# A change to a kernel

A Trainium2 kernel in Tile. Each change is traced through the code before it is run; then its result is given, and at the end why.

## The inputs

From the reference program:

~~~python
kernel_name = 'mk_decoder_postln_d2_seqx_r8_e9dd71'
~~~

The reference program's inputs, by name, type and shape:

~~~text
x: float32 [4, 256, 256]
ctx_1024: float32 [4, 256, 128]
fside_BxSx2_0: float32 [4, 256, 2]
L0_attn_Wq: float32 [256, 1024]
L0_attn_Wk: float32 [256, 1024]
L0_attn_Wv: float32 [256, 2048]
L0_attn_Wg: float32 [256, 2048]
L0_attn_Ws: float32 [256, 1024]
L0_attn_Wo: float32 [2048, 256]
L0_attn_g_norm_weight: float32 [128]
L0_xattn_in_proj_w: float32 [256, 128]
L0_xattn_conv_w: float32 [256, 4]
L0_xattn_conv_b: float32 [256]
L0_xattn_x_proj_w: float32 [40, 256]
L0_xattn_dt_proj_w: float32 [256, 8]
L0_xattn_dt_proj_b: float32 [256]
L0_xattn_A_log: float32 [256, 16]
L0_xattn_D: float32 [256]
L0_ffn_w_router: float32 [64, 256]
L0_ffn_wg: float32 [64, 256, 176]
L0_ffn_wv: float32 [64, 256, 176]
L0_ffn_wo: float32 [64, 176, 256]
L0_ffn_swg: float32 [256, 176]
L0_ffn_swv: float32 [256, 176]
L0_ffn_swo: float32 [176, 256]
L1_attn_wq: float32 [256, 256]
L1_attn_bq: float32 [256]
L1_attn_wk: float32 [256, 256]
L1_attn_bk: float32 [256]
L1_attn_wv: float32 [256, 256]
L1_attn_bv: float32 [256]
L1_attn_wo: float32 [256, 256]
L1_attn_bo: float32 [256]
L1_xattn_Wq: float32 [256, 256]
L1_xattn_Wkv: float32 [128, 512]
L1_xattn_Wout: float32 [256, 256]
L1_xattn_bout: float32 [256]
L1_ffn_c_fc: float32 [256, 1024]
L1_ffn_c_proj: float32 [256, 1024]
~~~

## The kernel

This version passes the check below. Parts that the changes do not touch are left out, as marked.

~~~python
from contextlib import ExitStack
import numpy as np
import concourse.bass as bass
import concourse.tile as tile
from concourse import mybir
from concourse._compat import with_exitstack
F32 = mybir.dt.float32
AF = mybir.ActivationFunctionType
ALU = mybir.AluOpType
AX = mybir.AxisListType
PSUM = bass.MemoryType.PSUM
P = 128
B, S, D = 4, 256, 256
NT = B * S // P
KD = D // P
EPS = 1e-5
MAGIC = 12582912.0
DX = D + 8
C_ID, C_MASK, C_BLK, C_IND, C_EXP, C_END = 0, 128, 512, 640, 648, 777
def constants():
    c = np.zeros((P, C_END), np.float32)
    i = np.arange(P)
    tri = (i[:, None] <= i[None, :]).astype(np.float32)
    c[:, C_ID:C_ID + P] = np.eye(P, dtype=np.float32)
    c[:, C_MASK:C_MASK + 128] = tri
    c[:, C_MASK + 128:C_MASK + 256] = 1.0
    c[:, C_MASK + 256:C_MASK + 384] = tri
    c[:, C_BLK:C_BLK + P] = i[:, None] // 16 == i[None, :] // 16
    c[:, C_IND:C_IND + 8] = i[:, None] // 16 == np.arange(8)[None, :]
    c[:, C_EXP:C_EXP + 64] = np.arange(64)
    c[:, C_EXP + 64:C_EXP + 128] = np.arange(64) * P
    c[:, C_EXP + 128] = i
    return c
class Net:
    def __init__(self, ctx, tc, a, out):
        self.tc, self.nc, self.a, self.out = tc, tc.nc, a, out
        nc = self.nc
        self.cpool = ctx.enter_context(tc.tile_pool(name="const", bufs=1))
# ... lines 39 to 67 stand in the diff
            self.nc.vector.tensor_copy(out, in_)
        else:
            self.nc.scalar.copy(out, in_)
    def mm(self, out, pairs):
        n = len(pairs)
        for i, (l, r) in enumerate(pairs):
            self.nc.tensor.matmul(out, lhsT=l, rhs=r, start=i == 0, stop=i == n - 1)
    def layernorm(self, ts, res):
        mv = self.ln_moments(res)
        self.ln_apply(ts, res, mv, self.ln_root(mv, len(ts)))
    def ln_moments(self, res):
        st = self.small.tile([P, 8, 6], F32, name="ln_st")
        mv = self.small.tile([P, 8, 2], F32, name="ln_mv")
        for i, r in enumerate(res):
            self.nc.vector.bn_stats(st[:, i, :], r)
            self.nc.vector.bn_aggr(mv[:, i, :], st[:, i, :])
        return mv
    def ln_root(self, mv, n):
        rs = self.small.tile([P, 8], F32, name="ln_rs")
        self.nc.scalar.activation(rs[:, :n], mv[:, :n, 1], AF.Sqrt, bias=self.eps)
        return rs
    def ln_apply(self, ts, res, mv, rs):
        n = len(ts)
        self.nc.vector.reciprocal(rs[:, :n], rs[:, :n])
        for i, t in enumerate(ts):
            self.nc.vector.tensor_scalar(
                self.x[t], res[i], mv[:, i, 0:1], rs[:, i:i + 1], ALU.subtract, ALU.mult
            )
    def transpose_x(self, b, pool, tag):
        nc = self.nc
        ps = pool.tile([P, KD, 2, P], F32, tag=tag, name=f"xtp{b}")
        for k in range(KD):
# ... lines 100 to 110 stand in the diff
        self.nc.sync.dma_start(out=t, in_=src.partition_broadcast(P))
        return t
    def l0_attn(self):
        nc, tc, a = self.nc, self.tc, self.a
        DK, DV, M, HH = 64, 128, 64, 8
        NS, DC, DR = 16, 4, 8
        NR, N2 = DR + 2 * NS, 2 * S
        tok = [slice(t * P, (t + 1) * P) for t in range(2)]
        with ExitStack() as ctx:
            wp = ctx.enter_context(tc.tile_pool(name="w0", bufs=1))
            p1 = ctx.enter_context(tc.tile_pool(name="a1", bufs=1))
            p2 = ctx.enter_context(tc.tile_pool(name="a2", bufs=2))
# ... lines 123 to 128 stand in the diff
                for n in names:
                    src, cols = a["L0_attn_W" + n], {"s": 512, "q": 512, "k": 512, "v": 1024, "g": 1024}.get(n)
# ... lines 131 to 140 stand in the diff
            def bank(name, shape=(512,)):
                return ps_g.tile([P, *shape], F32, tag="g", name=name)
            def slots(b, w, E, t):
# ... lines 144 to 164 stand in the diff
                    for z in range(2):
                        r = slice(z * 64, z * 64 + 64)
                        self.mm(ps[z][:, cs], [(lT[r, j, i], rT[r, j, t])])
                sb = [p2.tile([P, 384], F32, name="at", bufs=6) for _ in range(2)]
                for z in range(2):
                    nc.vector.tensor_mul(sb[z], ps[z], self.mask)
                return sb
            def over_i(out0, out1, m, rhs):
                self.mm(out0, [(m[:, 0:128], rhs(0))])
# ... lines 174 to 183 stand in the diff
                    nc.scalar.copy(xp[:, :, DC - 1:], ps)
                    acc = du[hf][c].rearrange("p (b s) -> p b s", s=S)
# ... lines 186 to 221 stand in the diff
                    st["bcs"][q] = bc
# ... lines 223 to 229 stand in the diff
                    row(q)
                    dA = pw.tile([P, N2], F32, name="dA", bufs=6)
                    nc.scalar.activation(dA, delta[hf][c], AF.Exp, scale=Am[:, c, n:n + 1])
                    if c == 0:
                        st["hs"][q] = pw.tile([P, 2, N2], F32, name="h", bufs=5)
                    nc.gpsimd.tensor_mul(st["hs"][q][:, c, :], du[hf][c], st["bcs"][q][:, 0, :])
                    nc.gpsimd.memset(dA.rearrange("p (b s) -> p b s", s=S)[:, :, 0:1], 0.0)
                    st["dAs"][i] = dA
                    st["given"] += 1
            def sums(lag):
                while len(st["sums"]) > lag:
                    hf, h = st["sums"].pop(0)
                    nc.gpsimd.dma_start(out=yssm[hf], in_=h, accum_op=ALU.add)
            def take(k):
                for _ in range(k):
                    i = st["done"]
                    if i == st["given"]:
                        return
                    hf, n, c = order[i]
                    q = i // 2
                    h = st["hs"][q][:, c, :]
                    nc.vector.tensor_tensor_scan(h, st["dAs"][i], h, 0.0, ALU.mult, ALU.add)
                    nc.vector.tensor_mul(h, h, st["bcs"][q][:, 1, :])
                    st["done"] += 1
                    if c:
                        st["sums"].append((hf, st["hs"][q]))
                        sums(1 if q + 1 < 2 * NS else 0)
                        row(q + 3)
            def gate_silu(b):
                gs = []
                for c in range(2):
                    g = p2.tile([P, S], F32, name="gz")
                    nc.scalar.activation(g, self.x[2 * b + c], AF.Silu)
                    gs.append(g)
                return gs
            def gate_mul(b, gs):
                assert st["done"] >= 2 * NS * (b // 2 + 1) + 2 * (b < 2)
                for c in range(2):
                    y = yssm[b // 2][:, c, b % 2 * S:b % 2 * S + S]
                    nc.vector.tensor_mul(y, y, gs[c])
            def gate_turn(b):
                ps = bank("yT", (2, D))
                for t in range(2):
                    for c in range(2):
                        l0 = b % 2 * S + t * P
                        nc.tensor.transpose(ps[:, t, c * P:(c + 1) * P], yssm[b // 2][:, c, l0:l0 + P], self.ident)
                res = []
                for t in range(2):
                    r = p2.tile([P, D], F32, tag="gz", name="res_s")
                    nc.vector.tensor_add(r, self.x[2 * b + t], ps[:, t, :])
                    res.append(r)
                return res, self.ln_moments(res)
            def gate_end(b, res, mv, rs):
                self.ln_apply([2 * b, 2 * b + 1], res, mv, rs)
                ps = bank("xtp", (KD, 2, P))
                for k in range(KD):
                    for j in range(2):
# ... lines 287 to 327 stand in the diff
                    es.append(e)
                ET = p1.tile([P, 4, S], F32, name="ET")
                for j in range(0, 4, 2):
                    ps = bank("et", (2, 2, P))
                    for i in range(2):
                        for t in range(2):
                            nc.tensor.transpose(ps[:, i, t, :], E[:, t, (j + i) * P:(j + i + 1) * P], self.ident)
                    nc.scalar.copy(ET[:, j:j + 2, :].rearrange("p j s -> p (j s)"), ps.rearrange("p i t s -> p (i t s)"))
                for t in range(2):
                    m = self.small.tile([P, HH], F32, name="mx")
                    nc.vector.tensor_reduce(m, es[t], AX.X, ALU.max)
                    nc.vector.tensor_sub(es[t], es[t], m.unsqueeze(2).to_broadcast([P, HH, M]))
                v, gs = (p1.tile([P, 2, HH * DV], F32, name=nm) for nm in ("v", "gs"))
                def values(t, c):
                    ps = bank("vg")
                    self.mm(ps, [(self.xT[b][:, k, tok[t]], w["v"][:, k, c * 512:c * 512 + 512]) for k in range(KD)])
                    nc.scalar.copy(v[:, t, c * 512:(c + 1) * 512], ps)
                def gates(t, c):
# ... lines 346 to 376 stand in the diff
                wts = [causal(ET, rT, j) for j in range(2)]
                def read(j):
                    for z in range(2):
                        h = 2 * j + z
# ... lines 381 to 432 stand in the diff
                        for i in range(4):
                            nc.tensor.transpose(ps[:, i, :], gs[:, t, (j + i) * DV:(j + i + 1) * DV], self.ident)
                        dst = ogT[:, j:j + 4, tok[t]]
                        if j:
                            nc.vector.tensor_scalar(dst, ps, gnw, None, ALU.mult)
                        else:
# ... lines 439 to 446 stand in the diff
                    self.mm(ps, [(ogT[:, h, tok[t]], w["o"][:, h, :]) for h in range(HH)])
                    r = p2.tile([P, D], F32, name="res") if hf else self.x[2 * b + t]
                    nc.vector.tensor_add(r, self.x[2 * b + t], ps)
                    res.append(r)
                gated = None
                if hf:
# ... lines 453 to 461 stand in the diff
    def l0_ffn(self, wpool):
        nc, tc, a = self.nc, self.tc, self.a
        NE, K, F, G = 64, 6, 176, 4
        FH = F // 2
        NOV, MAXOV = 4, self.MAXOV
        U32 = mybir.dt.uint32
        with ExitStack() as ctx:
            p1 = ctx.enter_context(tc.tile_pool(name="m1", bufs=1))
            p2 = ctx.enter_context(tc.tile_pool(name="m2", bufs=2))
            p3 = ctx.enter_context(tc.tile_pool(name="m3", bufs=3))
            pg = ctx.enter_context(tc.tile_pool(name="mg", bufs=2))
            ps_g = ctx.enter_context(tc.tile_pool(name="m_g", bufs=2, space=PSUM))
            ps_t = ctx.enter_context(tc.tile_pool(name="m_t", bufs=2, space=PSUM))
            ps_o = ctx.enter_context(tc.tile_pool(name="m_o", bufs=2, space=PSUM))
            wr, swg, swv, swo = (self.w[n] for n in ("wr", "swg", "swv", "swo"))
            xs, ys = self.xs, self.ys
# ... lines 478 to 480 left out
            def over_tiles(v):
                return v.unsqueeze(1).to_broadcast([P, NT, NE])
            xp = p1.tile([P, NT, DX], F32, name="xp")
            for t in range(NT):
                nc.scalar.copy(
                    xp[:, t, 0:D].rearrange("p (k j) -> p k j", k=KD), self.x[t].rearrange("p (j k) -> p k j", k=KD)
                )
                nc.gpsimd.tensor_scalar(xp[:, t, D + 6:DX], iota_p.to_broadcast([P, 2]), float(t * P), 6.0, ALU.add, ALU.mult)
            own = p1.tile([P, NE + NOV], F32, name="own")
            nc.gpsimd.tensor_scalar(own[:, 0:NE], e_base, iota_p, 1.0, ALU.add, ALU.add)
            nc.gpsimd.tensor_scalar(own[:, NE:], e_base[:, 0:NOV], own[:, NE - 1:NE], float(P), ALU.add, ALU.add)
            sc, cw, eq, pre, key = (p1.tile([P, NT, NE], F32, name=n) for n in ("sc", "cw", "eq", "pre", "key"))
            sel = p1.tile([P, NT + 1, NE], F32, name="sel")
            selc = p1.tile([P, NT + 1, NE], F32, name="selc")
            ps = ps_t.tile([P, NT, NE], F32, tag="t", name="lg")
            for t in range(NT):
                sl = slice((t % 2) * P, (t % 2) * P + P)
                self.mm(ps[:, t, :], [(self.xT[t // 2][:, k, sl], wr[:, k, :]) for k in range(KD)])
            mx = self.small.tile([P, NT], F32, name="rmx")
            nc.vector.tensor_reduce(mx, ps, AX.X, ALU.max)
            nc.vector.tensor_sub(sc, ps, mx.unsqueeze(2).to_broadcast([P, NT, NE]))
            nc.scalar.activation(sc, sc, AF.Exp)
            nc.vector.tensor_reduce(mx, sc, AX.X, ALU.add)
            nc.vector.reciprocal(mx, mx)
            nc.vector.tensor_mul(sc, sc, mx.unsqueeze(2).to_broadcast([P, NT, NE]))
            m8 = self.small.tile([P, NT, 8], F32, name="m8")
            for t in range(NT):
                nc.vector.max(m8[:, t, :], sc[:, t, :])
            s = sel[:, 0:NT, :]
            last = m8[:, :, K - 1:K].to_broadcast([P, NT, NE])
            nc.vector.tensor_tensor(s, sc, last, ALU.is_gt)
            nc.vector.tensor_tensor(eq, sc, last, ALU.is_equal)
            nc.vector.tensor_reduce(mx, s, AX.X, ALU.add)
# ... lines 514 to 524 left out
            n_e, more, upto, past = (p1.tile([P, NE], F32, name=n) for n in ("n_e", "more", "upto", "past"))
# ... lines 526 to 559 left out
                at = p2.tile([P, 2], U32, name="at")
# ... lines 561 to 568 left out
            def give(y, xg, key):
                n = xg.shape[1]
                f = p2.tile([P, G, K], F32, name="cmp")
                r = p2.tile([P, G], F32, name="cmp_n")
                to = p3.tile([P, G], U32, name="to")
                nc.vector.tensor_tensor(f[:, 0:n], xg[:, :, D:D + K], key.unsqueeze(2).to_broadcast([P, n, K]), ALU.is_gt)
                nc.vector.tensor_reduce(r[:, 0:n], f[:, 0:n], AX.X, ALU.add)
                nc.vector.tensor_tensor(to[:, 0:n], r[:, 0:n], xg[:, :, D + 6], ALU.add)
                for i in range(n):
                    put = nc.gpsimd.indirect_dma_start(
                        out=ys, out_offset=bass.IndirectOffsetOnAxis(ap=to[:, i:i + 1], axis=0),
                        in_=y[:, i, :], in_offset=None, bounds_check=B * S * K - 1, oob_is_err=False,
                    )
                    for other in back:
                        tc.declare_no_dep(put.ins, other.ins, reason="rows of their own")
                    back.append(put)
# ... lines 585 to 598 left out
            def experts(xg, ws):
# ... lines 600 to 604 left out
                xT = p3.tile([P, 2, KD, P], F32, name="xgT")
# ... lines 606 to 637 left out
            for g in range(NE // G):
                es = slice(g * G, (g + 1) * G)
# ... lines 640 to 653 left out
            def beyond(i):
# ... lines 655 to 663 left out
                if i < NOV:
                    key = own[:, NE + i:NE + i + 1]
                else:
                    key = p2.tile([P, 1], F32, name="key_o")
# ... lines 668 to 697 left out
    def l1_attn(self):
        nc, tc, a = self.nc, self.tc, self.a
        with ExitStack() as ctx:
            p1 = ctx.enter_context(tc.tile_pool(name="l1", bufs=1))
            p2 = ctx.enter_context(tc.tile_pool(name="l2", bufs=2))
# ... lines 703 to 713 left out
            for b in range(B):
                xT = self.xT[b]
# ... lines 716 to 764 left out
    def project(self, o, w, bias, t, pool, ps, tag):
        nc = self.nc
        pt = ps.tile([P, 2, P], F32, tag=tag, name="prt")
        for c in range(2):
            nc.tensor.transpose(pt[:, c, :], o[:, c * P:(c + 1) * P], self.ident)
        oT = pool.tile([P, 2, P], F32, name="oT")
        self.evac(oT, pt)
        pp = ps.tile([P, D], F32, tag=tag, name="prp")
        self.mm(pp, [(oT[:, c, :], w[:, c, :]) for c in range(2)])
        r = pool.tile([P, D], F32, name="res_p", bufs=4)
        nc.gpsimd.tensor_add(r, self.x[t], bias)
        nc.vector.tensor_add(r, r, pp)
        return r
    def l1_xattn(self):
        nc, tc, a = self.nc, self.tc, self.a
        H, HD, HP = 32, 8, 32
        SCALE = float(np.float32(1.0) / np.sqrt(np.float32(HD)))
        TWO_PI_HI, TWO_PI_LO = 6.28125, float(2 * np.pi - 6.28125)
        with ExitStack() as ctx:
            p1 = ctx.enter_context(tc.tile_pool(name="c1", bufs=1))
            p2 = ctx.enter_context(tc.tile_pool(name="c2", bufs=2))
            p3 = ctx.enter_context(tc.tile_pool(name="c3", bufs=3))
            ps_q = ctx.enter_context(tc.tile_pool(name="c_q", bufs=4, space=PSUM))
            ps_k = ctx.enter_context(tc.tile_pool(name="c_k", bufs=3, space=PSUM))
            ps_v = ctx.enter_context(tc.tile_pool(name="c_v", bufs=1, space=PSUM))
            wq, wkv, wo, bo, ctxT, pos = (self.w[n] for n in ("wq2", "wkv2", "wo2", "bo2", "ctxT", "pos"))
            ctxT = ctxT[:, 0, :]
# ... lines 792 to 815 left out
            def rope(src, t, pad):
                raw = p3.tile([P, H, 4, 2], F32, name="raw")
                nc.scalar.copy(raw.rearrange("p h f i -> p (h f i)"), src)
                dst = pad[:, :, 0:HD].rearrange("p h (f i) -> p h f i", i=2)
# ... lines 820 to 828 left out
            def bank(name, shape):
                return ps_q.tile([P, *shape], F32, tag="q", name=name)
            def turned(dst, pad, g):
                pt = bank("pt", (2, 2, P))
# ... lines 833 to 839 left out
            def prepare(b):
                kT, qT = (p3.tile([P, 8, S], F32, name=n) for n in ("kT2", "qT2"))
# ... lines 842 to 855 left out
                mx = p3.tile([P, 2, H], F32, name="mx2")
                return kT, v, qT, mx
            def logits(u, up, s):
                ws = [None] * 4
                for i in range(0, 4, 2):
                    now = []
                    if u:
                        kT, _, qT, _ = u
                        for j in (i, i + 1):
                            now.append((ps_k.tile([P, 2, S], F32, tag="k", name="lgk"), kT, qT, j))
                    if up:
                        kT, _, qT, _ = up
# ... lines 868 to 881 left out
            def place(u):
                _, _, qT, mx = u
                pt = bank("pm", (2, P))
# ... lines 885 to 900 left out
            def output(b, oT):
                res = []
                for t in range(2):
                    o = p2.tile([P, H, HD], F32, name="o2")
                    rs = p3.tile([P, H], F32, name="rs2")
                    for q in range(2):
                        pt = bank("pto", (16, HP))
# ... lines 908 to 912 left out
                        hs = slice(16 * q, 16 * q + 16)
# ... lines 914 to 918 left out
            us = [prepare(0), prepare(1)]
# ... lines 920 to 923 left out
            last, po = None, None
            for b in range(B):
                oT = p1.tile([P, 8, S], F32, name="oT2")
                for s in range(8):
                    steps = logits(us[b], us[b + 1] if b + 1 < B else None, s)
                    if last:
                        u, bl, sl, wl, oTl = last
                        if sl % 2 == 0:
                            po = ps_v.tile([P, 2, S], F32, name="po2")
# ... lines 933 to 952 left out
    def l1_ffn(self):
        nc, tc = self.nc, self.tc
        w1, w2 = self.w["cfc"], self.w["cpj"]
        NH = 1024
        with ExitStack() as ctx:
            p2 = ctx.enter_context(tc.tile_pool(name="f2", bufs=2))
            ps_h = ctx.enter_context(tc.tile_pool(name="f_h", bufs=2, space=PSUM))
            ps_t = ctx.enter_context(tc.tile_pool(name="f_t", bufs=2, space=PSUM))
            ps_o = ctx.enter_context(tc.tile_pool(name="f_o", bufs=2, space=PSUM))
            for b in range(B):
                res = []
                for i in range(2):
                    t = 2 * b + i
                    ph = ps_h.tile([P, NH], F32, name="ph")
                    for n in range(2):
                        sl = slice(n * 512, n * 512 + 512)
                        self.mm(ph[:, sl], [(self.xT[b][:, k, i * P:(i + 1) * P], w1[:, k, sl]) for k in range(KD)])
                    h = p2.tile([P, NH], F32, name="hr")
# ... lines 971 to 975 left out
                    nc.vector.tensor_scalar(xm, xm, EPS, None, ALU.max)
                    nc.vector.reciprocal(iv, xm)
                    nc.vector.tensor_scalar(h, h, iv, 255.0, ALU.mult, ALU.mult)
                    nc.vector.tensor_scalar(h, h, MAGIC, MAGIC, ALU.add, ALU.subtract)
                    nc.vector.tensor_scalar(xm, xm, 1.0 / 255.0, None, ALU.mult)
                    hT = p2.tile([P, NH // P, P], F32, name="hT")
                    for q in range(0, NH // P, 4):
                        pt = ps_t.tile([P, 4, P], F32, name="fpt")
                        for j in range(4):
                            nc.tensor.transpose(pt[:, j, :], h[:, (q + j) * P:(q + j + 1) * P], self.ident)
                        self.evac(hT[:, q:q + 4, :], pt)
                    po = ps_o.tile([P, D], F32, name="fpo")
                    self.mm(po, [(hT[:, j, :], w2[:, j, :]) for j in range(NH // P)])
                    r = p2.tile([P, D], F32, name="res_f", bufs=4)
                    nc.vector.scalar_tensor_tensor(r, po, xm, self.x[t], ALU.mult, ALU.add)
                    res.append(r)
# ... lines 992 to 995 left out
    def ternary(self, w, ps_o):
        nc = self.nc
        wf = w.rearrange("p k m -> p (k m)")
        sc = self.small.tile([P, 1], F32, name="tsc")
        iv = self.small.tile([P, 1], F32, name="tiv")
        nc.vector.tensor_reduce(sc, wf, AX.X, ALU.add, apply_absolute_value=True)
        ps = ps_o.tile([P, D], F32, tag="o", name="po")
        self.mm(ps[:, 0:1], [(self.ones, sc)])
        nc.vector.tensor_scalar(sc, ps[:, 0:1], 1.0 / (P * wf.shape[1]), EPS, ALU.mult, ALU.max)
        nc.vector.reciprocal(iv, sc)
# ... lines 1006 to 1029 stand in the diff
            ("wr", "L0_ffn_w_routerT"), ("swg", "L0_ffn_swg"), ("swv", "L0_ffn_swv"),
            ("wq1", "L1_attn_wqT"), ("wk1", "L1_attn_wkT"), ("wv1", "L1_attn_wvT"), ("wo1", "L1_attn_woT"),
            ("wq2", "L1_xattn_Wq"), ("wkv2", "L1_xattn_Wkv"), ("wo2", "L1_xattn_Wout"),
            ("cfc", "L1_ffn_c_fc"), ("cpj", "L1_ffn_c_projT"),
        ):
            w[name] = self.load(p, name, a[key])
        n = a["L0_ffn_swo"].shape[0] // 2
        w["swo"] = p.tile([n, 2, D], F32, name="swo")
        nc.sync.dma_start(out=w["swo"], in_=a["L0_ffn_swo"].rearrange("(p f) d -> p f d", p=n))
        for name, key in (("bk1", "L1_attn_bk"), ("bv1", "L1_attn_bv"), ("bo1", "L1_attn_bo"), ("bo2", "L1_xattn_bout")):
            w[name] = self.load_row(p, name, a[key])
        w["bq1"] = p.tile([P, 2], F32, name="bq1")
        nc.sync.dma_start(out=w["bq1"], in_=a["L1_attn_bq"].rearrange("(c p) -> p c", p=P))
        w["pos"] = p.tile([P, NT, 2], F32, name="pos")
        nc.sync.dma_start(out=w["pos"], in_=a["fside_BxSx2_0"].rearrange("(t p) c -> p t c", p=P))
    def run(self):
        tc = self.tc
        self.l0_attn()
        with tc.tile_pool(name="w_l1", bufs=1) as w1p:
            self.load_rest(w1p)
            with tc.tile_pool(name="w_moe", bufs=2) as wm:
# ... lines 1051 to 1057 left out
def layout(inputs):
    a = {k: np.asarray(v) for k, v in inputs.items()}
    d = {}
    x = a.pop("x").reshape(B * S, D)
    d["x"], d["xT"] = x, x.T
    d["ctxT"] = a.pop("ctx_1024").reshape(B * S, 128).T
    d["fside_BxSx2_0"] = a.pop("fside_BxSx2_0").reshape(B * S, 2)
# ... lines 1065 to 1069 left out
    d.update(a)
    d["consts"] = constants()
    return {k: np.ascontiguousarray(v) for k, v in d.items()}
def kernel(**inputs):
# ... lines 1074 to 1080 left out
    out = nc.dram_tensor("out_0", (B * S, D), F32, kind="ExternalOutput").ap()
# ... lines 1082 to 1085 left out
~~~

## The check

Each version is built for the chip and then run in the instruction-level simulator with its race detector on. The run must end, and the outputs must be finite and agree with the reference within bounds. A version can fail by a data race, a semaphore race, a deadlock, NaN or inf, wrong values, a read of memory that it has not written, or a refusal by the build. The simulator fills memory that was never written with NaN and refuses most reads of bytes that still belong to an earlier tile. Tile gives a tile its slot at its first write; tiles of one tag take their slots in the order in which the code first writes them, while other ready work may be reordered; a deadlock over slots is found when the kernel is built. The race detector takes semaphore waits and drains, with what follows from them, as order. Queue order serves between TensorE's matmuls and transposes, except in the row-tile case below; on another engine it does not order a compute instruction's write after an earlier compute instruction's read, whatever the distance. It also counts as data races, when nothing orders them, two engines on one PSUM bank and 32-partition quadrant, reads included; two matmuls from different row tiles of one tiling mode into one bank and quadrant; and two Pool instructions in which different Q7 cores both read or both write the same 16 partitions, the cores being counted from each operand's start partition. A wait on an engine's compute instruction covers its earlier compute instructions. Most reads of SBUF or PSUM bytes last written under another tensor's name are refused, padding included.

## Change 1, to the kernel above

~~~diff
--- before.py
+++ after.py
@@ -39,29 +39,25 @@
         self.xpool = ctx.enter_context(tc.tile_pool(name="xp", bufs=1))
         self.small = ctx.enter_context(tc.tile_pool(name="small", bufs=4))
         self.c = self.cpool.tile([P, C_END], F32, name="c")
-        nc.sync.dma_start(out=self.c, in_=a["consts"])
         self.ident = self.c[:, C_ID:C_ID + P]
         self.mask = self.c[:, C_MASK:C_MASK + 384]
         self.tri = self.c[:, C_MASK:C_MASK + 128]
         self.ones = self.c[:, C_MASK + 128:C_MASK + 256]
         self.eps = self.cpool.tile([P, 1], F32, name="eps")
         nc.gpsimd.memset(self.eps, EPS)
-        self.x, self.xT = [], []
-        xT = a["xT"].rearrange("(k p) t -> p k t", p=P)
-        for b in range(B):
-            t = self.xpool.tile([P, KD, S], F32, name=f"xT{b}")
-            nc.sync.dma_start(out=t, in_=xT[:, :, b * S:(b + 1) * S])
-            self.xT.append(t)
-        for t in range(NT):
-            xt = self.xpool.tile([P, D], F32, name=f"x{t}")
-            nc.scalar.dma_start(out=xt, in_=a["x"][t * P:(t + 1) * P, :])
-            self.x.append(xt)
+        self.xT = [self.xpool.tile([P, KD, S], F32, name=f"xT{b}") for b in range(B)]
+        self.x = [self.xpool.tile([P, D], F32, name=f"x{t}") for t in range(NT)]
         self.turn, self.w = 0, {}
         dram = ctx.enter_context(tc.tile_pool(name="dram", bufs=1, space=bass.MemoryType.DRAM))
         self.MAXOV = B * S * 6 // P - 1
         self.bc = [dram.tile([32, 2 * S], F32, name=f"bc{hf}") for hf in range(2)]
         self.xs = dram.tile([(64 + self.MAXOV) * P, DX], F32, name="xs")
         self.ys = dram.tile([B * S * 6, D], F32, name="ys")
+    def load_xT(self, b):
+        src = self.a["xT"].rearrange("(k p) t -> p k t", p=P)
+        self.nc.sync.dma_start(out=self.xT[b], in_=src[:, :, b * S:(b + 1) * S])
+    def load_x(self, t):
+        self.nc.scalar.dma_start(out=self.x[t], in_=self.a["x"][t * P:(t + 1) * P, :])
     def evac(self, out, in_):
         self.turn += 1
         if self.turn % 2:
@@ -100,11 +96,11 @@
             for j in range(2):
                 nc.tensor.transpose(ps[:, k, j, :], self.x[2 * b + j][:, k * P:(k + 1) * P], self.ident)
         self.evac(self.xT[b].rearrange("p k s -> p (k s)"), ps.rearrange("p k j s -> p (k j s)"))
-    def load(self, pool, name, src):
+    def load(self, pool, name, src, queue=None):
         n, m = src.shape
         k = n // P
         t = pool.tile([P, k, m], F32, name=name)
-        self.nc.sync.dma_start(out=t, in_=src.rearrange("(k p) m -> p k m", p=P))
+        (queue or self.nc.sync).dma_start(out=t, in_=src.rearrange("(k p) m -> p k m", p=P))
         return t
     def load_row(self, pool, name, src):
         t = pool.tile([P, src.shape[0]], F32, name=name)
@@ -123,6 +119,7 @@
             ps_g = ctx.enter_context(tc.tile_pool(name="a_g", bufs=2, space=PSUM))
             ps_a = ctx.enter_context(tc.tile_pool(name="a_a", bufs=4, space=PSUM))
             ps_k = ctx.enter_context(tc.tile_pool(name="a_k", bufs=1, space=PSUM))
+            pw = ctx.enter_context(tc.tile_pool(name="s_w", bufs=1))
             ctx.enter_context(tc.manual_schedule())
             def load_half(hf, names=("s", "q", "k", "v", "g", "o")):
                 w = {}
@@ -131,10 +128,22 @@
                     src = src[:, hf * cols:(hf + 1) * cols] if cols else src[hf * 1024:(hf + 1) * 1024, :]
                     w[n] = self.load(wp, f"w{n}0", src)
                 return w
+            self.load_xT(0)
+            w = load_half(0, ("s",))
+            nc.scalar.dma_start(out=self.c, in_=a["consts"])
             self.load_ssm()
-            w = load_half(0)
+            w.update(load_half(0, ("q", "k")))
+            self.load_xT(1)
+            w.update(load_half(0, ("v", "g")))
             gnw = wp.tile([P, 1], F32, name="gnw")
             nc.sync.dma_start(out=gnw, in_=a["L0_attn_g_norm_weight"].unsqueeze(1))
+            for t in range(2):
+                self.load_x(t)
+            w.update(load_half(0, ("o",)))
+            for b in range(2, B):
+                self.load_xT(b)
+            for t in range(2, NT):
+                self.load_x(t)
             names = ("inw", "ctxT", "xpw", "dtw", "convw", "convb", "dtb", "Am", "Dv")
             inw, ctxT, xpw, dtw, cw, cb, dtb, Am, Dv = (self.w[n] for n in names)
             ctxT = ctxT[:, 0, :]
@@ -144,21 +153,23 @@
                 ps = bank("s")
                 self.mm(ps, [(self.xT[b][:, k, tok[t]], w["s"][:, k, :]) for k in range(KD)])
                 nc.vector.tensor_scalar(E[:, t, :], ps, 32.0, -32.0, ALU.min, ALU.max)
-            def project(b, w, E):
+            def running(E):
+                rz = p1.tile([P, 2, 512], F32, name="rz")
+                for t in range(2):
+                    ps = bank("z")
+                    self.mm(ps, [(self.ones, E[:, i, :]) for i in range(t)] + [(self.tri, E[:, t, :])])
+                    nc.scalar.copy(rz[:, t, :], ps)
+                return rz
+            def project(b, w):
                 qT, kT = (p1.tile([P, 4, S], F32, name=n) for n in ("qT", "kT"))
-                for dst, wx, scale in ((qT, w["q"], DK ** -0.5), (kT, w["k"], 1.0)):
-                    for j in range(0, 4, 2):
+                for j in range(0, 4, 2):
+                    for dst, wx, scale in ((qT, w["q"], DK ** -0.5), (kT, w["k"], 1.0)):
                         ps = bank("qk", (2, S))
                         for i in range(2):
                             c0 = (j + i) * P
                             self.mm(ps[:, i, :], [(wx[:, k, c0:c0 + P], self.xT[b][:, k, :]) for k in range(KD)])
                         nc.scalar.activation(dst[:, j:j + 2, :], ps, AF.Copy, scale=scale)
-                rz = p1.tile([P, 2, 512], F32, name="rz")
-                for t in range(2):
-                    ps = bank("z")
-                    self.mm(ps, [(self.ones, E[:, i, :]) for i in range(t)] + [(self.tri, E[:, t, :])])
-                    nc.scalar.copy(rz[:, t, :], ps)
-                return qT, kT, rz
+                return qT, kT
             def causal(lT, rT, j):
                 ps = [ps_a.tile([P, 384], F32, tag="a", name="ps_at") for _ in range(2)]
                 for cs, i, t in ((slice(0, 256), slice(0, P), slice(0, S)), (slice(256, 384), slice(P, S), slice(P, S))):
@@ -174,10 +185,9 @@
                 self.mm(out1, [(m[:, 128:256], rhs(0)), (m[:, 256:384], rhs(1))])
             yssm = [p1.tile([P, 2, N2], F32, name=f"y{hf}") for hf in range(2)]
             delta, du = ([[p1.tile([P, N2], F32, name=f"{n}{hf}{c}") for c in range(2)] for hf in range(2)] for n in ("dl", "du"))
-            def conv(hf, pt):
-                us = []
+            def conv(hf):
                 for c in range(2):
-                    xp = pt.tile([P, 2, S + DC - 1], F32, name="xp_s", bufs=2)
+                    xp = pw.tile([P, 2, S + DC - 1], F32, tag="dA", name="xp_s", bufs=6)
                     nc.gpsimd.memset(xp[:, :, 0:DC - 1], 0.0)
                     ps = bank("xin", (2, S))
                     self.mm(ps, [(inw[:, 0, c * P:(c + 1) * P], ctxT[:, hf * N2:(hf + 1) * N2])])
@@ -186,36 +196,46 @@
                     nc.vector.tensor_scalar(acc, xp[:, :, 0:S], cw[:, c, 0:1], None, ALU.mult)
                     for j in range(1, DC):
                         nc.vector.scalar_tensor_tensor(acc, xp[:, :, j:j + S], cw[:, c, j:j + 1], acc, ALU.mult, ALU.add)
+            def conv_silu(hf):
                 for c in range(2):
-                    u = pt.tile([P, N2], F32, name=f"u{hf}{c}")
-                    nc.scalar.activation(u, du[hf][c], AF.Silu, bias=cb[:, c, :])
-                    us.append(u)
-                return us
-            def maps(hf, us, pt):
-                xd = pt.tile([NR, N2], F32, name=f"xd{hf}")
+                    nc.scalar.activation(yssm[hf][:, c, :], du[hf][c], AF.Silu, bias=cb[:, c, :])
+            def maps(hf):
+                xd = pw.tile([NR, N2], F32, tag="dA", name="xd", bufs=6)
                 ps = bank("xdp")
-                self.mm(ps[0:NR, :], [(xpw[:, c, :], us[c]) for c in range(2)])
+                self.mm(ps[0:NR, :], [(xpw[:, c, :], yssm[hf][:, c, :]) for c in range(2)])
                 nc.scalar.copy(xd, ps[0:NR, :])
                 nc.sync.dma_start(out=self.bc[hf], in_=xd[DR:NR, :])
-                ex, ln, rd = (pt.tile([P, 2, N2], F32, name=n) for n in ("ex", "ln", "rd"))
+                return xd
+            def maps_dt(hf, xd):
                 for c in range(2):
                     ps = bank("dtp")
                     self.mm(ps, [(dtw[:, c * P:(c + 1) * P], xd[0:DR, :])])
                     nc.vector.tensor_scalar(delta[hf][c], ps, dtb[:, c, :], 0.0, ALU.add, ALU.max)
-                    nc.scalar.activation(ex[:, c, :], ps, AF.Abs, bias=dtb[:, c, :])
-                nc.scalar.activation(ex, ex, AF.Exp, scale=-1.0)
-                nc.scalar.activation(ln, ex, AF.Ln, bias=1.0)
-                nc.vector.tensor_scalar(rd, ex, 1.0, 1.0, ALU.add, ALU.subtract)
-                nc.vector.tensor_sub(rd, ex, rd)
-                nc.vector.tensor_add(ln, ln, rd)
+                    nc.scalar.activation(du[hf][c], ps, AF.Abs, bias=dtb[:, c, :])
+            def steps_log(hf):
+                lns = []
                 for c in range(2):
-                    nc.vector.tensor_add(delta[hf][c], delta[hf][c], ln[:, c, :])
-                    nc.vector.tensor_mul(du[hf][c], delta[hf][c], us[c])
-                    nc.vector.tensor_scalar(yssm[hf][:, c, :], us[c], Dv[:, c, :], None, ALU.mult)
+                    nc.scalar.activation(du[hf][c], du[hf][c], AF.Exp, scale=-1.0)
+                for c in range(2):
+                    ln = pw.tile([P, N2], F32, tag="dA", name="ln", bufs=6)
+                    nc.scalar.activation(ln, du[hf][c], AF.Ln, bias=1.0)
+                    lns.append(ln)
+                return lns
+            def steps_of(hf, lns):
+                for c, ln in enumerate(lns):
+                    e, u, d = du[hf][c], yssm[hf][:, c, :], delta[hf][c]
+                    rd = pw.tile([P, N2], F32, tag="dA", name="rd", bufs=6)
+                    nc.vector.tensor_scalar(rd, e, 1.0, 1.0, ALU.add, ALU.subtract)
+                    nc.vector.tensor_sub(rd, e, rd)
+                    nc.vector.tensor_add(d, d, ln)
+                    nc.vector.tensor_add(d, d, rd)
+                    nc.vector.tensor_mul(e, d, u)
+                    nc.vector.tensor_scalar(u, u, Dv[:, c, :], None, ALU.mult)
+                st["halves"] = hf + 1
             order = [(hf, n, c) for hf in range(2) for n in range(NS) for c in range(2)]
-            st = dict(given=0, done=0, hs={}, bcs={}, dAs={}, sums=[])
+            st = dict(given=0, done=0, halves=0, hs={}, bcs={}, dAs={}, sums=[])
             def row(q):
-                if q < 2 * NS and q not in st["bcs"]:
+                if q < NS * st["halves"] and q not in st["bcs"]:
                     bc = pw.tile([P, 2, N2], F32, name="bc", bufs=3)
                     rows = self.bc[q // NS].rearrange("(k n) s -> n k s", k=2)[q % NS]
                     nc.sync.dma_start(out=bc, in_=rows.partition_broadcast(P))
@@ -223,7 +243,7 @@
             def give(k):
                 for _ in range(k):
                     i = st["given"]
-                    if i == len(order) or i - st["done"] == 6:
+                    if i == 2 * NS * st["halves"] or i - st["done"] == 6:
                         return
                     hf, n, c = order[i]
                     q = i // 2
@@ -287,41 +307,40 @@
                         nc.tensor.transpose(ps[:, k, j, :], self.x[2 * b + j][:, k * P:(k + 1) * P], self.ident)
                 nc.scalar.copy(self.xT[b].rearrange("p k s -> p (k s)"), ps.rearrange("p k j s -> p (k j s)"))
             units = [(hf, b) for hf in range(2) for b in range(B)]
-            with tc.tile_pool(name="s_t", bufs=1) as pt:
-                nc.scalar.activation(Am, Am, AF.Exp)
-                nc.vector.tensor_scalar(Am, Am, -1.0, None, ALU.mult)
-                us = [conv(hf, pt) for hf in range(2)]
-                E = p1.tile([P, 2, 512], F32, name="E")
-                for t in range(2):
-                    slots(0, w, E, t)
-                nc.scalar.activation(E, E, AF.Exp)
-                maps(0, us[0], pt)
-                ahead = (*project(0, w, E), E)
-                maps(1, us[1], pt)
-            pw = ctx.enter_context(tc.tile_pool(name="s_w", bufs=1))
-            for q in range(3):
-                row(q)
-            give(6)
-            self.clear_lists()
+            E = p1.tile([P, 2, 512], F32, name="E")
+            for t in range(2):
+                slots(0, w, E, t)
+            nc.scalar.activation(E, E, AF.Exp)
+            rz = running(E)
+            qT, kT = project(0, w)
+            conv(0)
+            nc.scalar.activation(Am, Am, AF.Exp)
+            nc.vector.tensor_scalar(Am, Am, -1.0, None, ALU.mult)
+            conv_silu(0)
+            ats = [causal(kT, qT, j) for j in range(2)]
+            xd = maps(0)
             gated = None
             for n, (hf, b) in enumerate(units):
-                qT, kT, rz, E = ahead
                 more = n + 1 < len(units)
+                if n + 1 == B:
+                    w1 = load_half(1, ("s", "q", "k"))
                 ok = [ps_k.tile([P, 512], F32, tag=f"k{t}", name="ok") for t in range(2)]
-                ats = [causal(kT, qT, j) for j in range(2)]
                 for j in range(HH // 2):
                     for z in range(2):
                         cs = slice((2 * j + z) * M, (2 * j + z) * M + M)
                         over_i(ok[0][:, cs], ok[1][:, cs], ats[j][z], lambda i: E[:, i, cs])
                     if j + 2 < HH // 2:
                         ats.append(causal(kT, qT, j + 2))
-                    if j == 0:
-                        nc.vector.reciprocal(rz[:, :, 0:256], rz[:, :, 0:256])
-                    if j == 1:
-                        nc.vector.reciprocal(rz[:, 0, 256:], rz[:, 0, 256:])
-                    take(1)
-                nc.vector.reciprocal(rz[:, 1, 256:], rz[:, 1, 256:])
-                es, mx = [], []
+                if n == 0:
+                    maps_dt(0, xd)
+                    lns = steps_log(0)
+                    for t in range(2):
+                        nc.vector.reciprocal(rz[:, t, :], rz[:, t, :])
+                if n == 2:
+                    xd = maps(1)
+                give(4)
+                take(1)
+                es = []
                 for t in range(2):
                     e = p2.tile([P, HH, M], F32, name="e")
                     nc.vector.tensor_mul(e.rearrange("p h m -> p (h m)"), ok[t], rz[:, t, :])
@@ -346,31 +365,45 @@
                     ps = bank("vg")
                     self.mm(ps, [(self.xT[b][:, k, tok[t]], w["g"][:, k, c * 512:c * 512 + 512]) for k in range(KD)])
                     nc.scalar.activation(gs[:, t, c * 512:(c + 1) * 512], ps, AF.Silu)
-                take(1)
                 values(0, 0)
                 values(0, 1)
+                if n == 2:
+                    maps_dt(1, xd)
+                    lns = steps_log(1)
                 for t in range(2):
                     nc.scalar.activation(es[t], es[t], AF.Exp)
+                if n == 0:
+                    steps_of(0, lns)
+                    for q in range(3):
+                        row(q)
+                else:
+                    take(2)
                 sm = self.small.tile([P, 2, HH], F32, name="sm")
                 for t in range(2):
                     nc.vector.tensor_reduce(sm[:, t, :], es[t], AX.X, ALU.add)
                     ef = es[t].rearrange("p h m -> p (h m)")
-                    nc.gpsimd.tensor_mul(ef, ef, rz[:, t, :])
-                nc.vector.tensor_mul(sm, sm, sm)
-                nc.vector.tensor_scalar(sm, sm, EPS * DV, None, ALU.mult)
+                    nc.vector.tensor_mul(ef, ef, rz[:, t, :])
                 values(1, 0)
                 values(1, 1)
-                give(3)
-                take(2)
+                if more:
+                    nb = units[n + 1][1]
+                    w_next = w if n + 1 != B else w1
+                    E = p1.tile([P, 2, 512], F32, name="E")
+                    for t in range(2):
+                        slots(nb, w_next, E, t)
+                    nc.scalar.activation(E, E, AF.Exp)
+                take(2 if n == 0 else 1)
+                nc.vector.scalar_tensor_tensor(sm, sm, EPS * DV, sm, ALU.mult, ALU.mult)
+                take(1)
                 rT = p1.tile([P, 4, S], F32, name="rT")
-                gates(0, 0)
-                for t in range(2):
-                    gates((1 + t) // 2, (1 + t) % 2)
+                for t in range(2):
                     ps = bank("rt", (4, P))
                     for j in range(4):
                         nc.tensor.transpose(ps[:, j, :], es[t].rearrange("p h m -> p (h m)")[:, j * P:(j + 1) * P], self.ident)
                     nc.scalar.copy(rT[:, :, tok[t]], ps)
-                gates(1, 1)
+                give(4)
+                for t in range(2):
+                    gates(t, 0)
                 if gated is not None:
                     gz = gate_silu(gated)
                 ms = self.small.tile([P, 2, HH], F32, name="ms")
@@ -381,52 +414,53 @@
                         over_i(po[0][:, h % 4, :], po[1][:, h % 4, :], wts[j][z], lambda i: v[:, i, h * DV:(h + 1) * DV])
                 def squares(q4):
                     cs = slice(q4 * 512, q4 * 512 + 512)
-                    sqs = []
-                    for t in range(2):
-                        sq = p2.tile([P, 4, DV], F32, name="sq")
-                        nc.scalar.activation(sq, po[t], AF.Square)
+                    sqs = [p2.tile([P, 4, DV], F32, name="sq") for t in range(2)]
+                    def gate(t):
                         nc.vector.tensor_mul(gs[:, t, cs], po[t].rearrange("p h d -> p (h d)"), gs[:, t, cs])
-                        sqs.append(sq)
+                    nc.scalar.activation(sqs[0], po[0], AF.Square)
+                    gate(1)
+                    nc.scalar.activation(sqs[1], po[1], AF.Square)
+                    gate(0)
                     return lambda: [
                         nc.vector.tensor_reduce(ms[:, t, q4 * 4:q4 * 4 + 4], sqs[t], AX.X, ALU.add) for t in range(2)
                     ]
                 po = [ps_k.tile([P, 4, DV], F32, tag=f"k{t}", name="po") for t in range(2)]
-                if gated is not None:
-                    gate_mul(gated, gz)
                 read(0)
                 wts.append(causal(ET, rT, 2))
                 read(1)
                 wts.append(causal(ET, rT, 3))
+                gates(0, 1)
                 first = squares(0)
-                if more:
-                    w_next = w if hf == units[n + 1][0] else load_half(1, ("s", "q", "k"))
-                    E = p1.tile([P, 2, 512], F32, name="E")
-                    slots(units[n + 1][1], w_next, E, 0)
-                first()
+                if gated is not None:
+                    gate_mul(gated, gz)
+                gates(1, 1)
                 po = [ps_k.tile([P, 4, DV], F32, tag=f"k{t}", name="po") for t in range(2)]
                 read(2)
+                first()
+                take(1)
                 if more:
-                    slots(units[n + 1][1], w_next, E, 1)
-                    nc.scalar.activation(E, E, AF.Exp)
-                    give(4)
+                    rz = running(E)
                 read(3)
                 squares(1)()
+                nc.vector.tensor_add(ms, ms, sm)
                 if gated is not None:
                     res_g, mv_g = gate_turn(gated)
-                nc.vector.tensor_add(ms, ms, sm)
-                take(1)
-                if more:
-                    ahead = (*project(units[n + 1][1], w_next, E), E)
+                if n + 1 == B:
+                    w_next.update(load_half(1, ("v", "g")))
                 nc.scalar.activation(ms, ms, AF.Sqrt, scale=1.0 / DV)
                 if gated is not None:
                     rs_g = self.ln_root(mv_g, 2)
+                if more:
+                    qT, kT = project(nb, w_next)
                 nc.vector.reciprocal(ms, ms)
                 for t in range(2):
                     o3 = gs[:, t, :].rearrange("p (h d) -> p h d", d=DV)
                     eng = nc.gpsimd if t else nc.vector
                     eng.tensor_mul(o3, o3, ms[:, t, :].unsqueeze(2).to_broadcast([P, HH, DV]))
+                if more:
+                    for t in range(2):
+                        nc.vector.reciprocal(rz[:, t, :], rz[:, t, :])
                 ogT = p1.tile([P, HH, S], F32, name="ogT")
-                take(1)
                 for t in range(2):
                     for j in range(0, HH, 4):
                         ps = bank("ot", (4, P))
@@ -439,8 +473,15 @@
                             nc.scalar.activation(dst, ps, AF.Copy, scale=gnw)
                 if gated is not None:
                     gate_end(gated, res_g, mv_g, rs_g)
-                give(6)
-                take(1)
+                if more:
+                    ats = [causal(kT, qT, j) for j in range(2)]
+                if n == 1:
+                    conv(1)
+                    conv_silu(1)
+                give(5)
+                take(3 if n else 4)
+                if n == 2:
+                    steps_of(1, lns)
                 res = []
                 for t in range(2):
                     ps = bank("po_", (D,))
@@ -453,9 +494,12 @@
                     mv = self.ln_moments(res)
                     self.ln_apply([2 * b, 2 * b + 1], res, mv, self.ln_root(mv, 2))
                     gated = b
-                if more and hf != units[n + 1][0]:
-                    w_next.update(load_half(1, ("v", "g", "o")))
+                if n + 1 == B:
+                    w_next.update(load_half(1, ("o",)))
+                if more:
                     w = w_next
+                    self.clear_lists(n, 7)
+            assert st["done"] == len(order)
             gate_mul(gated, gate_silu(gated))
             res_g, mv_g = gate_turn(gated)
             gate_end(gated, res_g, mv_g, self.ln_root(mv_g, 2))
@@ -1006,24 +1050,28 @@
         nc.vector.tensor_scalar(wf, wf, iv, MAGIC, ALU.mult, ALU.add)
         nc.vector.tensor_scalar(wf, wf, MAGIC, 1.0, ALU.subtract, ALU.min)
         nc.vector.tensor_scalar(wf, wf, -1.0, sc, ALU.max, ALU.mult)
-    def clear_lists(self):
-        none = self.xpool.tile([P, DX], F32, name="none")
-        self.nc.gpsimd.memset(none, 0.0)
-        self.nc.gpsimd.memset(none[:, D + 6:D + 7], float(8 * B * S))
-        for e in range(0, 64 + self.MAXOV, 4):
+    def clear_lists(self, part, parts):
+        if part == 0:
+            self.none = self.xpool.tile([P, DX], F32, name="none")
+            self.nc.gpsimd.memset(self.none, 0.0)
+            self.nc.gpsimd.memset(self.none[:, D + 6:D + 7], float(8 * B * S))
+        for e in range(4 * part, 64 + self.MAXOV, 4 * parts):
             n = min(4, 64 + self.MAXOV - e)
             self.nc.sync.dma_start(
-                out=self.xs.rearrange("(e p) d -> p e d", p=P)[:, e:e + n, :], in_=none.unsqueeze(1).to_broadcast([P, n, DX])
+                out=self.xs.rearrange("(e p) d -> p e d", p=P)[:, e:e + n, :],
+                in_=self.none.unsqueeze(1).to_broadcast([P, n, DX]),
             )
     def load_ssm(self):
         a, nc, w, p = self.a, self.nc, self.w, self.cpool
-        for name, key in (("inw", "in_proj_wT"), ("xpw", "x_proj_wT"), ("convw", "conv_w"), ("Am", "A_log")):
-            w[name] = self.load(p, name, a["L0_xattn_" + key])
+        w["ctxT"] = p.tile([P, 1, B * S], F32, name="ctxT")
+        nc.scalar.dma_start(out=w["ctxT"][:, 0, 0:2 * S], in_=a["ctxT"][:, 0:2 * S])
+        for name, key in (("inw", "in_proj_wT"), ("convw", "conv_w"), ("xpw", "x_proj_wT"), ("Am", "A_log")):
+            w[name] = self.load(p, name, a["L0_xattn_" + key], nc.scalar)
         for name, key in (("convb", "conv_b"), ("dtb", "dt_proj_b"), ("Dv", "D")):
-            w[name] = self.load(p, name, a["L0_xattn_" + key].unsqueeze(1))
+            w[name] = self.load(p, name, a["L0_xattn_" + key].unsqueeze(1), nc.scalar)
         w["dtw"] = p.tile(list(a["L0_xattn_dt_proj_wT"].shape), F32, name="dtw")
-        nc.sync.dma_start(out=w["dtw"], in_=a["L0_xattn_dt_proj_wT"])
-        w["ctxT"] = self.load(p, "ctxT", a["ctxT"])
+        nc.scalar.dma_start(out=w["dtw"], in_=a["L0_xattn_dt_proj_wT"])
+        nc.scalar.dma_start(out=w["ctxT"][:, 0, 2 * S:], in_=a["ctxT"][:, 2 * S:])
     def load_rest(self, p):
         a, nc, w = self.a, self.nc, self.w
         for name, key in (
~~~

### Trace

1. The diff, in order.
- - `__init__`: the loads of `xT`, `x` become `load_xT`/`load_x`, and that of `c` moves to `l0_attn`. `load` gains a queue.
- Pool `s_w` (`pw`) opens at the start of `l0_attn`, and pool `s_t` is gone. Loads are issued in a new order, some on ACT.
- `project` is split into `running` (`rz`) and `project` (`qT`, `kT`).
- `conv`, `maps`, `steps_log`, `steps_of`: `xp_s`, `xd`, `ln`, `rd` now use `pw` with `tag="dA"`, `bufs=6`. `u` lives in `yssm`, and the Abs/Exp value in `du`.
- `row` and `give` are bounded by `st["halves"]`.
- Unit loop: the second half's SSM preparation moves into units 1 and 2. `take`/`give` counts and places change, as do the places of `E`, `rz`, `ats`, `gates`, `squares`.
- `clear_lists` is split in 7 parts. `load_ssm` moves to the ACT queue, with `ctxT` in two pieces.

2. Loads. Is something read before it is written? `load_xT(0)`, `w["s"]` and `c` are issued before `slots(0, w, E, t)`. `load_x(t)` comes for all eight t before the first `self.x` reader. Both pieces of `ctxT` are written inside `load_ssm`, under the name `ctxT`, before `conv`. Closed.

3. `clear_lists(n, 7)` runs under `if more`, so n = 0 to 6. MAXOV is 1024·6/128 − 1 = 47, so e runs below 111. Part n starts at 4n with stride 28, and the seven residues cover 0, 4, …, 108, the last with 3 rows. `self.none` is created at part 0. Closed.

4. Buffers reused for `u` and the exponential. `conv` writes `du`, and `conv_silu` reads it into `yssm`. `maps` reads `yssm`, and `maps_dt` then overwrites `du` with Abs. `steps_of` reads `du` as e, writes `rd`, then `e = d*u`, and only then scales u by `Dv`. Each reader comes before its overwrite. For hf=1 no scan touches `du[1]` before `halves` becomes 2. Closed.

5. `E` across units. The next `E` (one slot) is first written by `slots(nb, ...)`. The old E's readers are `over_i` in the j loop and `running`, all earlier. The new `rz` is written in `running(E)`, after the last reads `ef*rz`. Closed.

6. Tag `dA`: six slots shared by `dA`, `xp_s`, `xd`, `ln`, `rd`. `give` stops only at `i - st["done"] == 6`, which counts dA tiles and none of the others. The (given, done) pairs follow.
- Unit 0: `give(4)` and the early takes find `halves` 0 or nothing given. After `steps_of(0)`, `give(4)` → (4,0), `take(1)` → (4,1), `give(5)` stops at 7−1=6 → (7,1), `take(4)` → (7,5).
- Unit 1: `give(4)` → (11,5). Takes 1, 2, 1, 1 → (11,10). `give(4)` → (15,10), `take(1)` → (15,11). `conv(1)` adds two `xp_s` to four live dA: six, which fits. `give(5)` → (17,11), `take(3)` → (17,14).

7. Do the `bc` slots (3) hang in these trips? In unit 0, i=6 calls `row(3)` while q=0 still needs `bcs[0][:,1,:]` at i=1. The DMA waits on SP and the multiply on Pool. DVE goes straight on to `take(4)`, whose i=1 needs only earlier dA and h, and frees the slot. No cycle.

8. Unit 2, first part. `maps(1)` takes a slot for `xd`, with dA14–16 live. `give(4)` gives 17, 18, 19 and stops → (20,14). dA19 is a seventh live tile, so ACT waits for the scan of i=14. `take(1)` follows directly on DVE, with no DVE instruction between that needs later ACT work. It passes → (20,15).

9. `maps_dt(1, xd)` releases `xd`, then `steps_log(1)` needs two `ln` slots. Live are dA15–19. The second `ln` waits for the scan of i=15, which is in `take(2)`. Does DVE need ACT work from behind that Ln first? The `es` Exp sits behind it, but its readers, `tensor_reduce(sm...)`, come after `take(2)`. It passes → (20,17).

10. The two `ln` tiles are read only in `steps_of(1, lns)`, at the end of unit 2 after `take(3 if n else 4)`. Then `take(2 if n == 0 else 1)` and `take(1)` → (20,19). Live: dA19, ln, ln, which is three slots. Now `give(4)`: i=20, 21, 22 fill all six. i=23 passes the guard, since 23−19=4, but its `nc.scalar.activation(dA, delta[hf][c], AF.Exp, ...)` has no slot. The next release can come only from the scan of i=19 or from `steps_of(1)`. By rotation the slot due is also dA19's.

11. Does the scan of i=19 come free on DVE? It is in the `take(1)` after `first()`. Between the give and that take, DVE has `squares(0)`: `nc.vector.tensor_mul(gs[:, t, cs], po[t]..., gs[:, t, cs])` for t=1 and t=0 with cs 0:512. Those columns of `gs` are written by `gates(t, 0)`, ACT Silu instructions coded after `give(4)`, hence behind dA23's activation on ACT. The Trainium skill's PSUM page gives the ScalarE and VectorE queues as strict FIFO.

12. The ring: ACT's dA23 waits for DVE's scan of i=19. That scan stands behind `gate(1)`, which waits for ACT's Silu of `gates(1, 0)`, which stands behind dA23. Could another release break it? `xd` and the `xp_s` are already gone from the count, and both `ln` are freed later still on DVE. Could reordering lift the Silu ahead? The block is under `tc.manual_schedule()`, whose name says that written order holds. Its body is not printed, so this remains the one doubt.

13. Later units hold no `ln` or `xd`, so the guard of 6 matches the 6 slots there. The changed `squares` order (ACT on `po[0]` while DVE has `po[1]`) keeps the two engines on separate tiles, tags `k0` and `k1`. No race appears there.

14. Forecast: the loads, `clear_lists` and the buffer reuse close by program order. The shared `dA` tag does not. In unit 2 the two `ln` tiles stand outside the guard, dA23 finds all six slots held, and ACT and DVE wait on each other. A slot deadlock found at the build is met first.

Verdict before the run: it deadlocks (chance of passing: 14 in 100).

### Result

The version deadlocked.

~~~text
DeadlockException: Deadlock detected!
Tile bc_1373 (needed by I-1374, InstDMACopy from kernel.py::241) is waiting for a slot of tag 'bc' (without tag= or offset=, a tile's tag is its name) of pool 's_w' (bufs=3); all of that tag's slots are held by bc_1072, bc_1217, bc_1247.
Tile dA_1279 (needed by I-1280, InstActivation from kernel.py::252) is waiting for a slot of tag 'dA' (without tag= or offset=, a tile's tag is its name) of pool 's_w' (bufs=6); all of that tag's slots are held by dA_1159, dA_1265, dA_1270, dA_1274, ln_1208, ln_1210.
Tile vg_1346 (needed by I-1347, InstMatmult from kernel.py::70) is waiting for a slot of tag 'g' of pool 'a_g' (bufs=2); all of that tag's slots are held by vg_1283, vg_1287.
If the tiles on a line above must be live at the same time, raise bufs= for their tag or give some of them another tag.
  line 1130, in kernel: with tile.TileContext(nc) as tc:
~~~

## Trying a fix

Steps 10 to 12 found this: `dA_1279` is dA23, blocked by dA19 to dA22 and `ln_1208`, `ln_1210`; `vg_1346` and `bc_1373` wait behind that ring. Unit 2's middle `give` must stop at three, because the six slots leave four beside both `ln` tiles.

~~~diff
--- before.py
+++ after.py
@@ -402,5 +402,5 @@
                         nc.tensor.transpose(ps[:, j, :], es[t].rearrange("p h m -> p (h m)")[:, j * P:(j + 1) * P], self.ident)
                     nc.scalar.copy(rT[:, :, tok[t]], ps)
-                give(4)
+                give(3 if n == 2 else 4)
                 for t in range(2):
                     gates(t, 0)
~~~

Unit 2 reaches (23,19) with six slots held, then (23,20). Its `give(5)` stops at (26,20); dA24 and dA25 wait only for scans 20 and 21 in the following `take(3)`. The result is (26,23), as intended, so later counts stay unchanged. One slot then serves `rd`, and the first `ln` frees another, provided any free slot may be taken. The remaining risk is a fault in later units that the deadlock hid. Chance of passing: 77 in 100.

The patched version passed the check.

The run confirms that giving three in unit 2 clears the deadlock; the patched version was not run on a chip. The patch cures the fault: unit 2 really holds one dA tile fewer there. It gives up dA23's early exponential, which moves to `give(5)`. The guard in `give` still does not count `ln`, `xd` or `xp_s`, so changed counts could bring the ring back. The pass does not show the forecast's later pairs, which rest on recounting.

## Why change 1 failed

A tile keeps its slot until its last access. That is Tile's rule, which the message does not state. A counter that throttles a tag's producer therefore bounds the live tiles of the tag only if it counts them all or leaves room for the rest. Going past the bound is not yet a deadlock: in steps 8 and 9 a seventh tile waited and the releasing scan could still run. At dA23 it could not. The ScalarE and VectorE FIFO comes from the Trainium skill's PSUM page. Before the change `ex`, `ln` and `rd` lay in pool `s_t`, closed before the first `give`, so the six slots in `s_w` held dA tiles alone and the guard matched them.

On a chip. The build stops while the instructions are being ordered, so no program exists and nothing reaches a chip.

The trace in hindsight. Steps 10 to 12 decided it. The counts (20,14), (20,17) and (20,19) recount correctly.

Step 5 is false: "The old E's readers are `over_i` in the j loop and `running`". The transposes into `ET` also read `E`; they too precede the next `slots`, so its close stands.

Step 6 is false: "`give` stops only at `i - st["done"] == 6`". It also stops at `i == 2 * NS * st["halves"]`.

"By rotation the slot due is also dA19's" in step 10 was a guess and not needed. The doubt in step 12, over `manual_schedule()`, is settled this far: no reordering lifted the Silu out of the ring.

To carry over. When temporaries are moved onto a tag whose producer is throttled by a counter, add the tiles the counter does not see to the live count at every give, and at every allocation of such a temporary. Where the total passes `bufs`, check whether the releasing instruction stands, on its queue, behind work that waits for the blocked engine.
